# A change to a kernel

A Trainium2 kernel in raw Bass. Each change is traced through the code before it is run; then its result is given, and at the end why.

## The inputs

The reference program's inputs, by name, type and shape:

~~~text
x: float32 [32, 128, 128]
ctx_1024: float32 [32, 128, 128]
mask_BxS2_bf0: bool [32, 128]
g_xattn: float32 [1]
g_ffn: float32 [1]
L0_xattn_Wq: float32 [128, 1024]
L0_xattn_Wk: float32 [128, 1024]
L0_xattn_Wv: float32 [128, 1024]
L0_xattn_Wo: float32 [1024, 128]
L0_xattn_bo: float32 [128]
L0_ffn_W_fc: float32 [512, 128]
L0_ffn_b_fc: float32 [512]
L0_ffn_A_fc: float32 [16, 128]
L0_ffn_B_fc: float32 [512, 16]
L0_ffn_W_proj: float32 [128, 512]
L0_ffn_b_proj: float32 [128]
L0_ffn_A_proj: float32 [16, 512]
L0_ffn_B_proj: float32 [128, 16]
~~~

## The kernel

This version passes the check below. Parts that the changes do not touch are left out, as marked.

~~~python
from contextlib import ExitStack
import concourse.bass as bass
import concourse.mybir as mybir
import numpy as np
F32 = mybir.dt.float32
F32R = mybir.dt.float32r
ALU = mybir.AluOpType
ACT = mybir.ActivationFunctionType
AX = mybir.AxisListType
P = 128
BATCHES, HEADS, DH = 32, 16, 64
INNER = HEADS * DH
FF, RANK = 512, 16
CHUNKS = FF // P
FEATS = INNER // P
SCALE = DH ** -0.5
EPS = 1e-5
BIG = 2.0 ** 127
FMAX = float(np.finfo(np.float32).max)
QMAX = 127.0
LORA_SCALE = 2.0
ROUND = 12582912.0
PAIRS = BATCHES // 2
BODY = 4
LEAD = 2
LOOPS = 4
LAST = BODY * LOOPS
GROUPS = BATCHES // 4
JOBS = [("qk", 0), ("qk", 1), ("v", 0), ("qk", 2), ("qk", 3), ("v", 1)]
LAST_JOBS = [("v", 0), ("v", 1)]
FIRST_JOBS = [("v", 0), ("v", 1), ("qk", 0), ("qk", 1), ("qk", 2), ("qk", 3)]
def there(i, c, end=BATCHES, per=BODY):
    return not isinstance(i, int) or 0 <= per * i + c < end
def pair_there(i, c, ahead):
    return there(i, c // 2 + ahead, PAIRS, BODY // 2)
def jobs_of(i, c):
    if isinstance(i, int) and BODY * i + c == 0:
        return FIRST_JOBS
    return JOBS if pair_there(i, c, 1) else LAST_JOBS if there(i, c) else []
def build(nc, x, ctx, mask, g_xattn, g_ffn, Wq, Wk, Wv, Wo, bo, W_fc, b_fc, A_fc, B_fc, W_proj,
          b_proj, A_proj, B_proj, out):
    st = ExitStack()
    with st:
        def sb(name, shape, dt=F32):
            return st.enter_context(nc.sbuf_tensor(name, shape, dt))
        def sem(name):
            return st.enter_context(nc.semaphore(name))
        X = sb("X", [P, BATCHES * P])
        CT = sb("CT", [P, BATCHES * P])
        maskb = sb("maskb", [P, BATCHES * P], mybir.dt.uint8)
        ident = sb("ident", [P, P])
# ... lines 52 to 54 left out
        tT_hi = sb("tT_hi", [P, 2, 4 * P], F32R)
        tT_lo = sb("tT_lo", [P, 2, 4 * P], F32R)
        qk = sb("qk", [P, 2, FEATS, 2, 2 * P])
# ... lines 58 to 68 left out
        Wq_hi = sb("Wq_hi", [P, INNER], F32R)
        Wq_lo = sb("Wq_lo", [P, INNER], F32R)
# ... lines 71 to 91 left out
        Wq_raw, Wk_raw = (prob[:, n, 0:8].rearrange("p h j -> p (h j)") for n in range(2))
        Wv_raw = probT[:, 0:8].rearrange("p h j -> p (h j)")
        hid = v[:, :].rearrange("p a b (f t) -> p a (b f) t", f=2)
        xn2 = (xn[:, :].rearrange("p a t -> p (a t)"), CT[:, 0:4 * P])
        A0, A1, A2, A3, T0, T1, O0, O1 = (
            st.enter_context(nc.psum_tensor(n, [P, 512], F32))
            for n in ("A0", "A1", "A2", "A3", "T0", "T1", "O0", "O1"))
        A, T, O = (A0, A1, A2, A3), (T0, T1), (O0, O1)
        FIRST_BANKS = (A0, A1, A2, A3, O0, O1, T1, T0)
        TURN_1 = O0
        TURN_X = (O1, O1, O1, O0, O1, O0, O1, O0)
        (ld_wq0, ld_wq1, ld_wk0, ld_wk1, ld_x0, ld_x1, ld_x2, ld_c0, ld_c1, ld_c2, ld_mask0, ld_mask, ld_wv0,
         ld_wv1, ld_wo, ld_bias, ld_gate, ld_ffn, ld_lora) = (sem(n) for n in (
             "ld_wq0", "ld_wq1", "ld_wk0", "ld_wk1", "ld_x0", "ld_x1", "ld_x2", "ld_c0", "ld_c1", "ld_c2",
             "ld_mask0", "ld_mask", "ld_wv0", "ld_wv1", "ld_wo", "ld_bias", "ld_gate", "ld_ffn",
             "ld_lora"))
# ... lines 108 to 113 left out
        (c0_hi, c0_lo, qk0_dve) = (sem(n) for n in ("c0_hi", "c0_lo", "qk0_dve"))
# ... lines 115 to 129 left out
        HALF = INNER // 2
        def place(j, e):
            return 4 * (2 * (j // 4) + e) + j % 4
        @block.sync
        def _(sp):
            maskb_v = mask.rearrange("(a b) j -> a (b j)", a=1)
            sp.dma_start(CT[:, 0:2 * P], ctx[:, 0:2 * P]).then_inc(ld_c0, 16)
            sp.dma_start(Wk_raw[:, 0:HALF], Wk[:, 0:HALF]).then_inc(ld_wk0, 16)
            sp.dma_start(Wq_raw[:, HALF:], Wq[:, HALF:]).then_inc(ld_wq1, 16)
            sp.dma_start(maskb[:, 0:4 * P], maskb_v[:, 0:4 * P].to_broadcast([P, 4 * P]))\
                .then_inc(ld_mask0, 16)
            sp.dma_start(Wv_raw[:, 0:HALF], Wv[:, 0:HALF]).then_inc(ld_wv0, 16)
            sp.dma_start(CT[:, 2 * P:4 * P], ctx[:, 2 * P:4 * P]).then_inc(ld_c1, 16)
            sp.dma_start(gates[:, 0:1], g_xattn.rearrange("(a b) -> a b", a=1)
                         .to_broadcast([P, 1])).then_inc(ld_gate, 16)
            sp.dma_start(gates[:, 1:2], g_ffn.rearrange("(a b) -> a b", a=1)
                         .to_broadcast([P, 1])).then_inc(ld_gate, 16)
            sp.dma_start(gbias[:, 0, :], bo.rearrange("(a b) -> a b", a=1)
                         .to_broadcast([P, P])).then_inc(ld_bias, 16)
            sp.dma_start(gbias[:, 1, :], b_proj.rearrange("(a b) -> a b", a=1)
                         .to_broadcast([P, P])).then_inc(ld_bias, 16)
            sp.dma_start(CT[:, 4 * P:], ctx[:, 4 * P:]).then_inc(ld_c2, 16)
            sp.dma_start(Wo_sb[:, :, :], Wo.rearrange("p (q d) -> p q d", d=P)).then_inc(ld_wo, 16)
            sp.dma_start(X[:, 6 * P:], x[:, 6 * P:]).then_inc(ld_x2, 16)
            sp.dma_start(maskb[:, 4 * P:], maskb_v[:, 4 * P:].to_broadcast([P, (BATCHES - 4) * P]))\
                .then_inc(ld_mask, 16)
            sp.dma_start(Wf[:, 0, :], W_fc).then_inc(ld_ffn, 16)
            sp.dma_start(Wf[:, 1, :], W_proj).then_inc(ld_ffn, 16)
            sp.dma_start(Afc[:, :], A_fc).then_inc(ld_lora, 16)
            sp.dma_start(Apr[:, :], A_proj).then_inc(ld_lora, 16)
            sp.dma_start(BfcT[:, :], B_fc).then_inc(ld_lora, 16)
            sp.dma_start(BprT[:, :], B_proj).then_inc(ld_lora, 16)
            sp.dma_start(bfc[:, :], b_fc).then_inc(ld_lora, 16)
            for c in range(GROUPS - 1):
                sp.wait_ge(f_out, c + 1)
                sp.dma_start(out[:, 4 * c * P:(4 * c + 4) * P], X[:, 4 * c * P:(4 * c + 4) * P])\
                    .then_inc(stored, 16)
            for n in range(2):
                b = BATCHES - 4 + 2 * n
                sp.wait_ge(f_out, GROUPS + n)
                sp.dma_start(out[:, b * P:(b + 2) * P], X[:, b * P:(b + 2) * P]).then_inc(stored, 16)
            sp.wait_ge(stored, 16 * (GROUPS + 1))
        @block.gpsimd
        def _(pool):
            pool.memset(ident[:, :], 0.0).then_inc(ident_set, 1)
            pool.memset(causal[:, :], 0.0).then_inc(consts_set, 1)
            pool.memset(power[:, :], -0.5).then_inc(consts_set, 1)
# ... lines 177 to 182 left out
            pool.wait_ge(consts_set, 3)
            def pair_rstd(i, c):
                pool.wait_ge(ln_stats, 5 * (2 * i + c) + 5)
                mv = meanvar[:, 2 * (c % 2):2 * (c % 2) + 2, 1]
                pool.tensor_tensor(rstd[:, 2 * (c % 2):2 * (c % 2) + 2], mv, power[:, 0:2], ALU.pow)\
                    .then_inc(ln_rstd, 1)
            def pair_resid(i, c):
                pool.wait_ge(ln_done, 2 * i + c + 1)
                xp = X_b[:, bass.ds(4 * i + 2 * c, 2), :]
                pool.tensor_tensor(xp, xp, gbias[:, 0:1, :].to_broadcast([P, 2, P]), ALU.add)\
                    .then_inc(resid_done, 1)
            def normalise(i, c, g):
                pool.wait_ge(inv_done, 4 * (4 * i + c) + g + 1)
                pr = prob[:, c % 2, 4 * g:4 * g + 4, :]
                pool.tensor_tensor(pr, pr, invsum[:, c % 2, 4 * g:4 * g + 4].unsqueeze(2)
                                   .to_broadcast([P, 4, P]), ALU.mult).then_inc(prob_done, 1)
            def ctx_split(i, c):
                if c >= 2:
                    pool.wait_ge(v_done, 4 * (2 * i + c - 1))
                keys, of = (slice(None), c % 2, slice(2 * P, 4 * P)), bass.ds((4 * i + 2 * c) * P, 2 * P)
                pool.tensor_copy(tT_hi[keys], CT[:, of]).then_inc(ctx_hi, 1)
                pool.wait_ge(ctx_hi, 2 * i + c)
                pool.sem_inc(pool_passed, 1)
                pool.tensor_tensor(tT_lo[keys], CT[:, of], tT_hi[keys].bitcast(F32), ALU.subtract)\
                    .then_inc(ctx_lo, 1)
            def slot(i, c):
                if there(i, c - 1):
                    normalise(i, c - 1, 3)
                ahead = c % 2 == 1 and pair_there(i, c, 2)
                if ahead:
                    pair_rstd(i, c // 2 + 2)
                if there(i, c):
                    for g in range(3):
                        normalise(i, c, g)
                if ahead:
                    pair_resid(i, c // 2 + 2)
                    ctx_split(i, c // 2 + 2)
            def wk_split():
                pool.wait_ge(w_hi, 2)
                pool.tensor_tensor(Wk_lo[:, HALF:], Wk_raw[:, HALF:], Wk_hi[:, HALF:].bitcast(F32),
                                   ALU.subtract).then_inc(wk_lo1, 1)
            def wv_split(n):
                pool.wait_ge(wv_hi, n + 1)
                cut = slice(HALF * n, HALF * n + HALF)
                pool.tensor_tensor(Wv_lo[:, cut], Wv_raw[:, cut], Wv_hi[:, cut].bitcast(F32),
                                   ALU.subtract).then_inc(wv_lo, 1)
            def gate_biases():
                pool.wait_ge(gates_ready, 1)
                pool.wait_ge(ld_bias, 32)
                pool.tensor_tensor(gbias[:, :, :], gbias[:, :, :],
                                   gates[:, :].unsqueeze(2).to_broadcast([P, 2, P]), ALU.mult)\
                    .then_inc(gbias_ready, 1)
                pool.wait_ge(gbias_ready, 1)
            pair_rstd(0, 0)
            wk_split()
            pool.wait_ge(ld_c1, 16)
            ctx_split(0, 1)
            pair_rstd(0, 1)
            wv_split(0)
            wv_split(1)
            slot(0, 0)
            gate_biases()
            pair_resid(0, 0)
            pair_resid(0, 1)
# ... lines 247 to 251 left out
            def group_rstd(c):
                pool.wait_ge(f_stats, 5 * c + 5)
                pool.tensor_tensor(rstd[:, :], meanvar[:, :, 1], power[:, :], ALU.pow)\
                    .then_inc(f_rstd, 1)
            def group_resid(c):
                pool.wait_ge(f_norm, c + 1)
                xg = X_b[:, 4 * c:4 * c + 4, :]
                pool.tensor_tensor(xg, xg, gbias[:, 1:2, :].to_broadcast([P, 4, P]), ALU.add)\
                    .then_inc(f_resid, 1)
            def weight_1_lo():
                pool.wait_ge(w1_hi_ready, 1)
                pool.tensor_tensor(W1_lo[:, :], Wt[:, 0, :], W1_hi[:, :].bitcast(F32), ALU.subtract)\
                    .then_inc(w12_ready, 1)
            def weight_2():
                pool.wait_ge(wprep, 14)
                pool.tensor_tensor(W2T[:, :, :].rearrange("p c d -> p (c d)"), Wt[:, 1, :],
                                   gates[:, 1:2].to_broadcast([P, FF]), ALU.mult).then_inc(w12_ready, 1)
# ... lines 269 to 277 left out
            for c in range(3, GROUPS):
                group_rstd(c)
                group_resid(c)
        @block.scalar
        def _(act):
            act.dma_start(X[:, 0:2 * P], x[:, 0:2 * P]).then_inc(ld_x0, 16)
            act.dma_start(Wk_raw[:, HALF:], Wk[:, HALF:]).then_inc(ld_wk1, 16)
            act.dma_start(Wq_raw[:, 0:HALF], Wq[:, 0:HALF]).then_inc(ld_wq0, 16)
            act.dma_start(X[:, 2 * P:6 * P], x[:, 2 * P:6 * P]).then_inc(ld_x1, 16)
            act.dma_start(Wv_raw[:, HALF:], Wv[:, HALF:]).then_inc(ld_wv1, 16)
            def weights_hi(hi, raw, n, loaded, scale=1.0):
                cut = slice(HALF * n, HALF * n + HALF)
                act.wait_ge(loaded, 16)
                return act.activation(hi[:, cut], raw[:, cut], ACT.Copy, scale=scale)
            def turn_hi(i, c, bank):
                act.wait_ge(turn_done, 2 * i + c + 1)
                act.activation(tT_hi[:, c % 2, 0:2 * P], bank[:, 0:2 * P], ACT.Copy).then_inc(thi_done, 1)
            def qk_copy(i, c, j, bank):
                act.wait_ge(qk_done, FEATS * (2 * i + c) + j + 1)
                act.activation(qk[:, c % 2, j], bank[:, :].rearrange("p (a t) -> p a t", a=2),
                               ACT.Copy).then_inc(qk_out, 1)
            def exps(i, c, g):
                act.wait_ge(masked_done, 4 * (4 * i + c) + g + 1)
                for h in range(4 * g, 4 * g + 4):
                    e = act.activation(prob[:, c % 2, h, :], prob[:, c % 2, h, :], ACT.Exp,
                                       bias=rowmin[:, c % 2, h:h + 1], scale=-1.0,
                                       accum_out=rowsum[:, c % 2, h:h + 1])
                e.then_inc(exp_done, 1)
            def probT_copy(i, c, g):
                act.wait_ge(turned_done, 4 * (4 * i + c) + g + 1)
                if c >= 1:
                    act.wait_ge(heads_done, 2 * (4 * i + c))
                act.activation(probT[:, 4 * g:4 * g + 4, :], T0[:, :].rearrange("p (h j) -> p h j", h=4),
                               ACT.Copy).then_inc(probT_act, 1)
            def jobs(i, c, some):
                for n in some if pair_there(i, c, 1) else ():
                    kind, which = jobs_of(i, c)[n]
                    if kind == "qk":
                        qk_copy(i, c // 2 + 1, 4 * (c % 2) + which, A[n % 4])
            def slot(i, c, filler=None):
                if there(i, c - 1):
                    exps(i, c - 1, 3)
                    probT_copy(i, c - 1, 0)
                first = isinstance(i, int) and 4 * i + c == 0
                if there(i, c):
                    exps(i, c, 0)
                if first:
                    turn_hi(0, 1, TURN_1)
                if there(i, c - 1) and not pair_there(i, c, 1):
                    probT_copy(i, c - 1, 2)
                if there(i, c):
                    exps(i, c, 1)
                if there(i, c - 1) and pair_there(i, c, 1):
                    probT_copy(i, c - 1, 2)
                if filler:
                    filler()
                jobs(i, c, (0, 1) if not first else (2, 3, 4, 5))
                if there(i, c):
                    exps(i, c, 2)
                jobs(i, c, (3, 4) if not first else ())
                if c % 2 == 1 and pair_there(i, c, 2):
                    turn_hi(i, c // 2 + 2, A2)
            weights_hi(Wk_hi, Wk_raw, 0, ld_wk0).then_inc(w_hi, 1)
            weights_hi(Wk_hi, Wk_raw, 1, ld_wk1).then_inc(w_hi, 1)
            act.wait_ge(turn_done, 1)
            act.activation(tT_hi[:, 0, 0:2 * P], T1[:, 0:2 * P], ACT.Copy).then_inc(thi_done, 1)
            weights_hi(Wq_hi, Wq_raw, 0, ld_wq0, -SCALE).then_inc(w_hi, 1)
            weights_hi(Wq_hi, Wq_raw, 1, ld_wq1, -SCALE).then_inc(w_hi, 1)
            for j in range(0, FEATS, 2):
                act.wait_ge(qk_done, j + 1)
                act.activation(qk[:, 0, j], FIRST_BANKS[j][:, :].rearrange("p (a t) -> p a t", a=2),
                               ACT.Copy).then_inc(qk_out, 2)
                if j < 4:
                    weights_hi(Wv_hi, Wv_raw, j // 2, (ld_wv0, ld_wv1)[j // 2]).then_inc(wv_hi, 1)
            act.wait_ge(ld_gate, 32)
            act.activation(gates[:, :], gates[:, :], ACT.Tanh).then_inc(gates_ready, 1)
            for c in range(LEAD):
                slot(0, c)
            with act.Fori(0, LOOPS) as i:
                for c in range(LEAD, LEAD + BODY):
                    slot(i, c)
            def weight_1_hi():
                act.wait_ge(wprep, 13)
                act.activation(W1_hi[:, :], Wt[:, 0, :], ACT.Copy).then_inc(w1_hi_ready, 1)
            def turned_hi(c):
                act.wait_ge(f_turned, c + 1)
                act.activation(tT_hi[:, c % 2], TURN_X[c][:, :], ACT.Copy).then_inc(f_hi, 1)
            def gelu(c, f):
                act.wait_ge(f_up, 4 * c + f + 1)
                if c >= 2:
                    act.wait_ge(f_down, c - 1)
                act.activation(hid[:, c % 2, f], A[f][:, :], ACT.Gelu, bias=bfc[:, f:f + 1])\
                    .then_inc(f_gelu, 1)
# ... lines 371 to 380 left out
        def _(dve):
            def pair_stats(i, c):
                k = 5 * (2 * i + c)
                for r in range(2):
                    dve.bn_stats(stats[:, 2 * (c % 2) + r, :],
                                 X[:, bass.ds((4 * i + 2 * c + r) * P, P)]).then_inc(ln_stats, 1)
                dve.wait_ge(ln_stats, k + 2)
                dve.sem_inc(passed, 1)
                for r in range(2):
                    s = 2 * (c % 2) + r
                    dve.bn_aggr(meanvar[:, s, :], stats[:, s, :]).then_inc(ln_stats, 1)
                dve.wait_ge(ln_stats, k + 4)
                mv = meanvar[:, 2 * (c % 2):2 * (c % 2) + 2, 1]
                dve.tensor_scalar(mv, mv, EPS, None, ALU.add).then_inc(ln_stats, 1)
            def pair_norm(i, c):
                dve.wait_ge(ln_rstd, 2 * i + c + 1)
                if c >= 2:
                    dve.wait_ge(turn_done, 2 * i + c - 1)
                for r in range(2):
                    s = 2 * (c % 2) + r
                    n = dve.tensor_scalar(xn[:, c % 2, P * r:P * r + P],
                                          X[:, bass.ds((4 * i + 2 * c + r) * P, P)],
                                          meanvar[:, s, 0:1], rstd[:, s:s + 1],
                                          ALU.subtract, ALU.mult)
                n.then_inc(ln_done, 1)
            def turn_lo(i, c, bank):
                dve.wait_ge(thi_done, 2 * i + c + 1)
                dve.tensor_tensor(tT_lo[:, c % 2, 0:2 * P], bank[:, 0:2 * P],
                                  tT_hi[:, c % 2, 0:2 * P].bitcast(F32), ALU.subtract)\
                    .then_inc(tlo_done, 1)
            def v_copy(i, c, w, bank):
                dve.wait_ge(v_done, 4 * (2 * i + c) + w + 1)
                dve.tensor_copy(v[:, c % 2, w // 2, 512 * (w % 2):512 * (w % 2) + 512], bank[:, :])\
                    .then_inc(v_out, 1)
            def values_copy(i, c, which):
                v_copy(i, c // 2, 2 * (c % 2) + which, A[jobs_of(i, c).index(("v", which)) % 4])
            def batch_bias(i, c):
                if c >= 2 or not isinstance(i, int):
                    dve.wait_ge(masked_done, 4 * (4 * i + c - 2) + 4)
                dve.scalar_tensor_tensor(out=bias[:, c % 2, :],
                                         in0=maskb[:, bass.ds((4 * i + c) * P, P)], scalar=BIG,
                                         in1=causal[:, :], op0=ALU.mult, op1=ALU.max)\
                    .then_inc(bias_done, 1)
            def mask_max(i, c, g):
                if g == 0:
                    dve.wait_ge(bias_done, 4 * i + c + 1)
                dve.wait_ge(scores_done, 4 * (4 * i + c) + g + 1)
                if c >= 2:
                    dve.wait_ge(turned_done, 4 * (4 * i + c - 2) + g + 1)
                dve.sem_inc(passed, 1)
                for n in range(4):
                    h = 4 * g + n
                    m = dve.tensor_tensor_reduce(prob[:, c % 2, h, :], A[g][:, n * P:n * P + P],
                                                 bias[:, c % 2, :], 1.0, FMAX, ALU.add, ALU.min,
                                                 rowmin[:, c % 2, h:h + 1])
                m.then_inc(masked_done, 1)
            def inverse(i, c, g):
                dve.wait_ge(exp_done, 4 * (4 * i + c) + g + 1)
                cut = slice(4 * g, 4 * g + 4)
                dve.reciprocal(invsum[:, c % 2, cut], rowsum[:, c % 2, cut]).then_inc(inv_done, 1)
            def probT_copy(i, c, g):
                dve.wait_ge(turned_done, 4 * (4 * i + c) + g + 1)
                if c >= 1:
                    dve.wait_ge(heads_done, 2 * (4 * i + c))
                dve.tensor_copy(probT[:, 4 * g:4 * g + 4, :], T1[:, :].rearrange("p (h j) -> p h j", h=4))\
                    .then_inc(probT_dve, 1)
            def headT_copy(i, c, o):
                dve.wait_ge(heads_done, 2 * (4 * i + c) + o + 1)
                if c >= 1:
                    dve.wait_ge(y_done, 4 * i + c)
                dve.tensor_copy(headT[:, 512 * o:512 * o + 512], O[o][:, :]).then_inc(headT_done, 1)
            def add_y(i, c):
                dve.wait_ge(y_done, 4 * i + c + 1)
                dve.wait_ge(resid_done, 2 * i + c // 2 + 1)
                xb = X[:, bass.ds((4 * i + c) * P, P)]
                dve.tensor_tensor(xb, O0[:, 0:P], xb, ALU.add).then_inc(x_done, 1)
            def slot(i, c, filler=None):
                first = isinstance(i, int) and 4 * i + c == 0
                if there(i, c - 2):
                    headT_copy(i, c - 2, 0)
                    headT_copy(i, c - 2, 1)
                if there(i, c):
                    mask_max(i, c, 0)
                    if first:
                        pair_norm(0, 1)
                    mask_max(i, c, 1)
                if there(i, c - 1):
                    inverse(i, c - 1, 3)
                if there(i, c - 1):
                    probT_copy(i, c - 1, 1)
                if there(i, c):
                    mask_max(i, c, 2)
                    if first:
                        turn_lo(0, 1, TURN_1)
                    mask_max(i, c, 3)
                if there(i, c + 1):
                    batch_bias(i, c + 1)
                if there(i, c):
                    inverse(i, c, 0)
                if c % 2 == 1 and pair_there(i, c, 2):
                    pair_norm(i, c // 2 + 2)
                if there(i, c - 2) and pair_there(i, c, 1):
                    add_y(i, c - 2)
                if there(i, c - 1):
                    probT_copy(i, c - 1, 3)
                if there(i, c - 2) and not pair_there(i, c, 1):
                    add_y(i, c - 2)
                soon = first or not pair_there(i, c, 1)
                if there(i, c):
                    values_copy(i, c, 0)
                    if soon:
                        values_copy(i, c, 1)
                    inverse(i, c, 1)
                if filler:
                    filler()
                if c % 2 == 0 and pair_there(i, c, 2):
                    pair_stats(i, c // 2 + 2)
                if there(i, c):
                    inverse(i, c, 2)
                if there(i, c) and not soon:
                    values_copy(i, c, 1)
                if c % 2 == 1 and pair_there(i, c, 2):
                    turn_lo(i, c // 2 + 2, A2)
            def wq_split(n):
                dve.wait_ge(w_hi, n + 3)
                cut = slice(HALF * n, HALF * n + HALF)
                dve.scalar_tensor_tensor(out=Wq_lo[:, cut], in0=Wq_raw[:, cut], scalar=-SCALE,
                                         in1=Wq_hi[:, cut].bitcast(F32), op0=ALU.mult,
                                         op1=ALU.subtract).then_inc(wq_lo, 1)
            def wk_split():
                dve.wait_ge(w_hi, 1)
                dve.tensor_tensor(Wk_lo[:, 0:HALF], Wk_raw[:, 0:HALF], Wk_hi[:, 0:HALF].bitcast(F32),
                                  ALU.subtract).then_inc(wk_lo0, 1)
            def first_qk_copy(j):
                dve.wait_ge(qk_done, j + 1)
                dve.tensor_copy(qk[:, 0, j], FIRST_BANKS[j][:, :].rearrange("p (a t) -> p a t", a=2))\
                    .then_inc(qk0_dve, 1)
            dve.wait_ge(ld_x0, 16)
            pair_stats(0, 0)
            dve.wait_ge(ld_c0, 16)
            dve.tensor_copy(tT_hi[:, 0, 2 * P:], CT[:, 0:2 * P]).then_inc(c0_hi, 1)
            dve.wait_ge(c0_hi, 1)
            dve.tensor_tensor(tT_lo[:, 0, 2 * P:], CT[:, 0:2 * P], tT_hi[:, 0, 2 * P:].bitcast(F32),
                              ALU.subtract).then_inc(c0_lo, 1)
            pair_norm(0, 0)
            wk_split()
            dve.wait_ge(thi_done, 1)
            dve.tensor_tensor(tT_lo[:, 0, 0:2 * P], T1[:, 0:2 * P], tT_hi[:, 0, 0:2 * P].bitcast(F32),
                              ALU.subtract).then_inc(tlo_done, 1)
            dve.wait_ge(consts_set, 3)
            dve.wait_ge(ld_mask0, 16)
            batch_bias(0, 0)
            wq_split(0)
            wq_split(1)
            dve.wait_ge(ld_x1, 16)
            pair_stats(0, 1)
            first_qk_copy(1)
            first_qk_copy(3)
            first_qk_copy(5)
            first_qk_copy(7)
            def gate_wo():
                dve.wait_ge(gates_ready, 1)
                dve.wait_ge(ld_wo, 16)
                dve.tensor_scalar(Wo_sb[:, :, :], Wo_sb[:, :, :], gates[:, 0:1], None, ALU.mult)\
                    .then_inc(wo_ready, 1)
            def weight_range(n):
                dve.wait_ge(ld_ffn, 32)
                dve.tensor_reduce(wabs[:, n:n + 1], Wf[:, n, :], AX.X, ALU.max,
                                  apply_absolute_value=True).then_inc(wprep, 1)
            def weight_max():
                dve.wait_ge(wmax_turned, 1)
                dve.tensor_reduce(wmax[:, :], O1[0:2, 0:P], AX.X, ALU.max).then_inc(wprep, 1)
                dve.wait_ge(wprep, 3)
                dve.tensor_copy(wrow[:, :], wmax[:, 0:1].to_broadcast([2, P])).then_inc(wprep, 1)
            def weight_scale():
                dve.wait_ge(wmax_turned, 2)
                dve.tensor_scalar(wscale[:, 0:2], O1[:, 0:2], 1.0 / QMAX, None, ALU.mult)\
                    .then_inc(wprep, 1)
                dve.wait_ge(wprep, 5)
                dve.reciprocal(wscale[:, 2:4], wscale[:, 0:2]).then_inc(wprep, 1)
# ... lines 561 to 577 left out
            def add_lora(n):
                dve.wait_ge(wprep, 12)
                dve.wait_ge(lora_ready, n + 1)
                dve.scalar_tensor_tensor(out=Wt[:, n, :], in0=O1[:, :], scalar=LORA_SCALE,
                                         in1=Wt[:, n, :], op0=ALU.mult, op1=ALU.add)\
                    .then_inc(wprep, 1)
            def group_stats(c):
                k = 5 * c
                for b in range(4):
                    s = dve.bn_stats(stats[:, b, :], X[:, (4 * c + b) * P:(4 * c + b + 1) * P])
                    s.then_inc(f_stats, 1) if b in (1, 3) else None
                dve.wait_ge(f_stats, k + 2)
                dve.sem_inc(passed, 1)
# ... lines 591 to 608 left out
            def turned_lo(c):
                dve.wait_ge(f_hi, c + 1)
                dve.tensor_tensor(tT_lo[:, c % 2], TURN_X[c][:, :], tT_hi[:, c % 2].bitcast(F32),
                                  ALU.subtract).then_inc(f_lo, 1)
# ... lines 613 to 623 left out
            def filler(b):
                if b in (18, 19):
                    weight_range(b - 18)
                if b == 20:
                    weight_max()
                if b == 21:
                    weight_scale()
                if b in (22, 23):
                    quantise(b - 22)
                if b in (24, 25):
                    add_lora(b - 24)
                if b == 27:
                    dve.wait_ge(x_done, 4)
                    group_stats(0)
                if b == 28:
                    group_norm(0)
                if b == 29:
                    dve.wait_ge(x_done, 8)
                    group_stats(1)
                if b == 30:
                    group_norm(1)
                if b == 31:
                    turned_lo(0)
                    dve.wait_ge(x_done, 12)
                    group_stats(2)
                if b == 32:
                    turned_lo(1)
                    group_norm(2)
# ... lines 652 to 662 left out
        def _(pe):
            def split3(dst, w_hi, w_lo, m_hi, m_lo):
                pe.matmul(dst, w_hi, m_hi, start=True, stop=False)
                pe.matmul(dst, w_hi, m_lo, start=False, stop=False)
                return pe.matmul(dst, w_lo, m_hi, start=False, stop=True)
            def turn(i, c, bank):
                pe.wait_ge(ln_done, 2 * i + c + 1)
                for r in range(2):
                    m = pe.transpose(bank[:, r * P:r * P + P], xn[:, c % 2, r * P:r * P + P], ident[:, :])
                m.then_inc(turn_done, 1)
            def project_qk(i, c, j, bank):
                cut = slice(j * P, j * P + P)
                split3(bank[:, 0:2 * P], Wq_hi[:, cut], Wq_lo[:, cut],
                       tT_hi[:, c % 2, 0:2 * P], tT_lo[:, c % 2, 0:2 * P])
                split3(bank[:, 2 * P:4 * P], Wk_hi[:, cut], Wk_lo[:, cut],
                       tT_hi[:, c % 2, 2 * P:4 * P], tT_lo[:, c % 2, 2 * P:4 * P]).then_inc(qk_done, 1)
            def project_v(i, c, w, bank):
                keys = slice((2 + w // 2) * P, (3 + w // 2) * P)
                cols = slice(512 * (w % 2), 512 * (w % 2) + 512)
                split3(bank[:, :], tT_hi[:, c % 2, keys], tT_lo[:, c % 2, keys],
                       Wv_hi[:, cols], Wv_lo[:, cols]).then_inc(v_done, 1)
            def job(i, c, n):
                (kind, which), r, b = jobs_of(i, c)[n], c % 2, 4 * i + c
                first = isinstance(i, int) and b == 0
                pair = c // 2 + (kind == "qk")
                if n < 4:
                    pe.wait_ge(masked_done, 4 * b + n + 1)
                elif first:
                    pe.wait_ge(v_out, n - 3)
                else:
                    pe.wait_ge(qk_out, FEATS * (2 * i + c // 2 + 1) + 4 * r + n - 3)
                if kind == "qk":
                    if which == 0:
                        pe.wait_ge(tlo_done, 2 * i + pair + 1)
                        pe.wait_ge(ctx_lo, 2 * i + pair)
                    project_qk(i, pair, 4 * r + which, A[n % 4])
                else:
                    if first:
                        pe.wait_ge(wv_lo, which + 1)
                    project_v(i, pair, 2 * r + which, A[n % 4])
            def scores(i, c):
                r, par = c % 2, c // 2 % 2
                first = isinstance(i, int) and 4 * i + c == 0
                if first:
                    pe.wait_ge(qk_out, 4)
                    pe.wait_ge(qk0_dve, 2)
                elif pair_there(i, c - 1, 1):
                    pe.wait_ge(qk_out, FEATS * (2 * i + (c - 1) // 2 + 1) + 4 * ((c - 1) % 2) + 4)
                    pe.wait_ge(v_out, 2 * (4 * i + c))
                else:
                    pe.wait_ge(v_out, 2 * (4 * i + c))
                    pe.wait_ge(masked_done, 4 * (4 * i + c))
                q = slice(r * P, r * P + P)
                for j in range(FEATS):
                    if j == 4 and first:
                        pe.wait_ge(qk_out, FEATS)
                        pe.wait_ge(qk0_dve, 4)
                    elif j == 4 and r == 0 and pair_there(i, c - 1, 2):
                        pe.wait_ge(tlo_done, 2 * i + c // 2 + 2)
                    for e in range(2):
                        rows = slice(DH * e, DH * e + DH)
                        m = pe.matmul(A[2 * (j // 4) + e][:, j % 4 * P:j % 4 * P + P],
                                      qk[rows, par, j, 0, q], qk[rows, par, j, 1, q],
                                      start=True, stop=True)
                        if j % 4 == 3:
                            m.then_inc(scores_done, 1)
            def turn_probs(i, c, g):
                b = 4 * i + c
                pe.wait_ge(prob_done, 4 * b + g + 1)
                if not (isinstance(i, int) and b == 0) or g >= 2:
                    pe.wait_ge((probT_act, probT_dve)[g % 2], 2 * b + g // 2)
                for n in range(4):
                    t = pe.transpose(T[g % 2][:, n * P:n * P + P], prob[:, c % 2, 4 * g + n, :],
                                     ident[:, :])
                t.then_inc(turned_done, 1)
            def attend(i, c, o1_read):
                b = 4 * i + c
                par, r = c // 2 % 2, c % 2
                pe.wait_ge(v_out, 4 * (2 * i + c // 2) + 2 * r + 2)
                if not (isinstance(i, int) and b == 0):
                    pe.wait_ge(headT_done, 2 * b)
# ... lines 744 to 746 left out
                for j in range(FEATS):
# ... lines 748 to 754 left out
                    if j % 4 == 3:
                        m.then_inc(heads_done, 1)
            def project(i, c, part=range(FEATS)):
                b = 4 * i + c
                pe.wait_ge(headT_done, 2 * b + 2)
# ... lines 760 to 764 left out
                if FEATS - 1 in part:
                    m.then_inc(y_done, 1)
            filler_read = {20: (wprep, 3), 21: (wprep, 5), 24: (wprep, 13), 25: (wprep, 14),
                           31: (f_lo, 1), 32: (f_lo, 2)}
            def slot(i, c, filler=None):
                jobs = pair_there(i, c, 1)
                if there(i, c):
                    scores(i, c)
                if there(i, c - 1):
                    turn_probs(i, c - 1, 0)
                    turn_probs(i, c - 1, 1)
                early = 2 if there(i, c - 1) and not there(i, c - 2) else 0
                for n in range(early):
                    job(i, c, n)
                if there(i, c - 2) and jobs:
                    project(i, c - 2)
                if filler:
                    pe.wait_ge(headT_done, 2 * (4 * i + c - 2) + 2)
                    filler()
                if there(i, c - 2) and not jobs:
                    project(i, c - 2, range(FEATS // 2) if there(i, c - 1) else range(FEATS))
                if there(i, c - 1):
                    turn_probs(i, c - 1, 2)
                    turn_probs(i, c - 1, 3)
                    if not jobs:
                        project(i, c - 2, range(FEATS // 2, FEATS))
                    if not there(i, c):
                        ups(0, range(2, CHUNKS))
                if there(i, c):
                    for n in range(early, len(jobs_of(i, c))):
                        job(i, c, n)
                        if isinstance(i, int) and 4 * i + c == 0 and n == 0:
                            turn(0, 1, TURN_1)
                if c % 2 == 1 and pair_there(i, c, 2):
                    pe.wait_ge(v_out, 2 * (4 * i + c) + 1)
                    turn(i, c // 2 + 2, A2)
                if there(i, c - 1):
                    attend(i, c - 1, filler_read.get(4 * i + c) if filler else None)
            def first_turn(bank):
                for r in range(2):
                    m = pe.transpose(bank[:, r * P:r * P + P], xn[:, 0, r * P:r * P + P], ident[:, :])
                m.then_inc(turn_done, 1)
            def first_project(W_hi, W_lo, j, at, part=range(3)):
                cut, t = slice(j * P, j * P + P), slice(at, at + 2 * P)
                w, m = (W_hi, W_hi, W_lo), (tT_hi, tT_lo, tT_hi)
                for n in part:
                    s = pe.matmul(FIRST_BANKS[j][:, t], w[n][:, cut], m[n][:, 0, t],
                                  start=(n == 0), stop=(n == 2))
                return s
            def warm(n):
                for _ in range(n):
                    pe.matmul(T1[:, 0:P], ident[:, :], ident[:, :], start=True, stop=True)
            pe.wait_ge(ident_set, 2)
            warm(12)
            pe.wait_ge(c0_lo, 1)
            pe.wait_ge(w_hi, 1)
            for j in range(4):
                first_project(Wk_hi, Wk_lo, j, 2 * P, range(2))
            pe.wait_ge(ln_done, 1)
            first_turn(T1)
            pe.wait_ge(wk_lo0, 1)
            for j in range(4):
                first_project(Wk_hi, Wk_lo, j, 2 * P, range(2, 3))
            pe.wait_ge(wk_lo1, 1)
            for j in range(4, FEATS):
                if j == 6:
                    pe.wait_ge(tlo_done, 1)
                first_project(Wk_hi, Wk_lo, j, 2 * P)
            for j in range(FEATS):
                if j % 4 == 0:
                    pe.wait_ge(wq_lo, j // 4 + 1)
                first_project(Wq_hi, Wq_lo, j, 0).then_inc(qk_done, 1)
            for c in range(LEAD):
                slot(0, c)
            with pe.Fori(0, LOOPS) as i:
                for c in range(LEAD, LEAD + BODY):
                    slot(i, c)
            def lora_ba(n):
                pe.wait_ge(ld_lora, 80)
# ... lines 844 to 850 left out
            def turn_range():
                pe.wait_ge(wprep, 2)
                pe.transpose(O1[0:2, 0:P], wabs[:, :], ident[:, :]).then_inc(wmax_turned, 1)
            def turn_max():
                pe.wait_ge(wprep, 4)
                pe.transpose(O1[:, 0:2], wrow[:, :], ident[0:2, 0:2]).then_inc(wmax_turned, 1)
            def turn_x(c):
                pe.wait_ge(f_norm, c + 1)
                if c == 3:
                    pe.wait_ge(x_done, BATCHES)
                elif c > 0:
                    pe.wait_ge(f_lo, c if c < 3 else c - 1)
                for b in range(4):
                    t = pe.transpose(TURN_X[c][:, b * P:b * P + P], xn2[c % 2][:, b * P:b * P + P],
                                     ident[:, :])
                t.then_inc(f_turned, 1)
            def ups(c, part=range(CHUNKS)):
# ... lines 868 to 870 left out
                for f in part:
                    if c == 0:
                        pe.wait_ge(masked_done, 4 * (BATCHES - 1) + f + 1)
                        pe.wait_ge(v_out, 2 * BATCHES)
                    else:
                        pe.wait_ge(f_gelu, 4 * (c - 1) + f + 1)
                    split3(A[f][:, :], W1_hi[:, f * P:f * P + P], W1_lo[:, f * P:f * P + P],
                           tT_hi[:, c % 2], tT_lo[:, c % 2]).then_inc(f_up, 1)
            def downs(c):
                pe.wait_ge(f_gelu, 4 * c + 4)
# ... lines 881 to 911 left out
_INS = ["x", "ctx_1024", "mask_BxS2_bf0", "g_xattn", "g_ffn", "L0_xattn_Wq", "L0_xattn_Wk",
# ... lines 913 to 925 left out
    elif name in ("L0_ffn_W_fc", "L0_ffn_B_fc", "L0_ffn_B_proj"):
        a = a.T
    return np.ascontiguousarray(a)
def kernel(**inputs):
# ... lines 930 to 933 left out
    for name in _INS:
        a = lay(name, np.asarray(inputs[name]))
        arrays[f"in_{name}"] = a
        args.append(nc.dram_tensor(f"in_{name}", a.shape, mybir.dt.from_np(a.dtype),
                                   kind="ExternalInput").ap())
    args.append(nc.dram_tensor("out", (P, BATCHES * P), F32, kind="ExternalOutput").ap())
# ... lines 940 to 943 left out
~~~

## The check

Each version is built for the chip and then run in the instruction-level simulator with its race detector on. The run must end, and the outputs must be finite and agree with the reference within bounds. A version can fail by a data race, a semaphore race, a deadlock, NaN or inf, wrong values, a read of memory that it has not written, or a refusal by the build. The simulator fills memory that was never written with NaN and refuses most reads of bytes that still belong to an earlier tile.

## Change 1, to the kernel above

~~~diff
--- before.py
+++ after.py
@@ -27,8 +27,8 @@
 LAST = BODY * LOOPS
 GROUPS = BATCHES // 4
 JOBS = [("qk", 0), ("qk", 1), ("v", 0), ("qk", 2), ("qk", 3), ("v", 1)]
+FIRST_JOBS = [("qk", 0), ("qk", 1), ("qk", 2), ("qk", 3)]
 LAST_JOBS = [("v", 0), ("v", 1)]
-FIRST_JOBS = [("v", 0), ("v", 1), ("qk", 0), ("qk", 1), ("qk", 2), ("qk", 3)]
 def there(i, c, end=BATCHES, per=BODY):
     return not isinstance(i, int) or 0 <= per * i + c < end
 def pair_there(i, c, ahead):
@@ -97,8 +97,8 @@
             st.enter_context(nc.psum_tensor(n, [P, 512], F32))
             for n in ("A0", "A1", "A2", "A3", "T0", "T1", "O0", "O1"))
         A, T, O = (A0, A1, A2, A3), (T0, T1), (O0, O1)
-        FIRST_BANKS = (A0, A1, A2, A3, O0, O1, T1, T0)
-        TURN_1 = O0
+        FIRST_BANKS = (O0, O1, T0, T1, A2, A3, O0, O1)
+        FIRST_TURN, TURN_1, FIRST_V = A0, T1, (T0, O0)
         TURN_X = (O1, O1, O1, O0, O1, O0, O1, O0)
         (ld_wq0, ld_wq1, ld_wk0, ld_wk1, ld_x0, ld_x1, ld_x2, ld_c0, ld_c1, ld_c2, ld_mask0, ld_mask, ld_wv0,
          ld_wv1, ld_wo, ld_bias, ld_gate, ld_ffn, ld_lora) = (sem(n) for n in (
@@ -135,7 +135,7 @@
             maskb_v = mask.rearrange("(a b) j -> a (b j)", a=1)
             sp.dma_start(CT[:, 0:2 * P], ctx[:, 0:2 * P]).then_inc(ld_c0, 16)
             sp.dma_start(Wk_raw[:, 0:HALF], Wk[:, 0:HALF]).then_inc(ld_wk0, 16)
-            sp.dma_start(Wq_raw[:, HALF:], Wq[:, HALF:]).then_inc(ld_wq1, 16)
+            sp.dma_start(Wk_raw[:, HALF:], Wk[:, HALF:]).then_inc(ld_wk1, 16)
             sp.dma_start(maskb[:, 0:4 * P], maskb_v[:, 0:4 * P].to_broadcast([P, 4 * P]))\
                 .then_inc(ld_mask0, 16)
             sp.dma_start(Wv_raw[:, 0:HALF], Wv[:, 0:HALF]).then_inc(ld_wv0, 16)
@@ -218,7 +218,7 @@
                     pair_resid(i, c // 2 + 2)
                     ctx_split(i, c // 2 + 2)
             def wk_split():
-                pool.wait_ge(w_hi, 2)
+                pool.wait_ge(w_hi, 3)
                 pool.tensor_tensor(Wk_lo[:, HALF:], Wk_raw[:, HALF:], Wk_hi[:, HALF:].bitcast(F32),
                                    ALU.subtract).then_inc(wk_lo1, 1)
             def wv_split(n):
@@ -235,9 +235,10 @@
                 pool.wait_ge(gbias_ready, 1)
             pair_rstd(0, 0)
             wk_split()
+            pair_rstd(0, 1)
+            pool.wait_ge(ln_done, 2)
             pool.wait_ge(ld_c1, 16)
             ctx_split(0, 1)
-            pair_rstd(0, 1)
             wv_split(0)
             wv_split(1)
             slot(0, 0)
@@ -281,8 +282,8 @@
         @block.scalar
         def _(act):
             act.dma_start(X[:, 0:2 * P], x[:, 0:2 * P]).then_inc(ld_x0, 16)
-            act.dma_start(Wk_raw[:, HALF:], Wk[:, HALF:]).then_inc(ld_wk1, 16)
             act.dma_start(Wq_raw[:, 0:HALF], Wq[:, 0:HALF]).then_inc(ld_wq0, 16)
+            act.dma_start(Wq_raw[:, HALF:], Wq[:, HALF:]).then_inc(ld_wq1, 16)
             act.dma_start(X[:, 2 * P:6 * P], x[:, 2 * P:6 * P]).then_inc(ld_x1, 16)
             act.dma_start(Wv_raw[:, HALF:], Wv[:, HALF:]).then_inc(ld_wv1, 16)
             def weights_hi(hi, raw, n, loaded, scale=1.0):
@@ -319,10 +320,8 @@
                     exps(i, c - 1, 3)
                     probT_copy(i, c - 1, 0)
                 first = isinstance(i, int) and 4 * i + c == 0
-                if there(i, c):
+                if there(i, c) and not first:
                     exps(i, c, 0)
-                if first:
-                    turn_hi(0, 1, TURN_1)
                 if there(i, c - 1) and not pair_there(i, c, 1):
                     probT_copy(i, c - 1, 2)
                 if there(i, c):
@@ -331,17 +330,17 @@
                     probT_copy(i, c - 1, 2)
                 if filler:
                     filler()
-                jobs(i, c, (0, 1) if not first else (2, 3, 4, 5))
+                jobs(i, c, (0, 1, 2, 3) if first else (0, 1))
                 if there(i, c):
                     exps(i, c, 2)
-                jobs(i, c, (3, 4) if not first else ())
+                jobs(i, c, () if first else (3, 4))
                 if c % 2 == 1 and pair_there(i, c, 2):
                     turn_hi(i, c // 2 + 2, A2)
             weights_hi(Wk_hi, Wk_raw, 0, ld_wk0).then_inc(w_hi, 1)
+            act.wait_ge(turn_done, 1)
+            act.activation(tT_hi[:, 0, 0:2 * P], FIRST_TURN[:, 0:2 * P], ACT.Copy).then_inc(thi_done, 1)
+            weights_hi(Wq_hi, Wq_raw, 0, ld_wq0, -SCALE).then_inc(w_hi, 1)
             weights_hi(Wk_hi, Wk_raw, 1, ld_wk1).then_inc(w_hi, 1)
-            act.wait_ge(turn_done, 1)
-            act.activation(tT_hi[:, 0, 0:2 * P], T1[:, 0:2 * P], ACT.Copy).then_inc(thi_done, 1)
-            weights_hi(Wq_hi, Wq_raw, 0, ld_wq0, -SCALE).then_inc(w_hi, 1)
             weights_hi(Wq_hi, Wq_raw, 1, ld_wq1, -SCALE).then_inc(w_hi, 1)
             for j in range(0, FEATS, 2):
                 act.wait_ge(qk_done, j + 1)
@@ -349,6 +348,8 @@
                                ACT.Copy).then_inc(qk_out, 2)
                 if j < 4:
                     weights_hi(Wv_hi, Wv_raw, j // 2, (ld_wv0, ld_wv1)[j // 2]).then_inc(wv_hi, 1)
+            turn_hi(0, 1, TURN_1)
+            exps(0, 0, 0)
             act.wait_ge(ld_gate, 32)
             act.activation(gates[:, :], gates[:, :], ACT.Tanh).then_inc(gates_ready, 1)
             for c in range(LEAD):
@@ -413,7 +414,9 @@
                 dve.tensor_copy(v[:, c % 2, w // 2, 512 * (w % 2):512 * (w % 2) + 512], bank[:, :])\
                     .then_inc(v_out, 1)
             def values_copy(i, c, which):
-                v_copy(i, c // 2, 2 * (c % 2) + which, A[jobs_of(i, c).index(("v", which)) % 4])
+                bank = FIRST_V[which] if isinstance(i, int) and 4 * i + c == 0 \
+                    else A[jobs_of(i, c).index(("v", which)) % 4]
+                v_copy(i, c // 2, 2 * (c % 2) + which, bank)
             def batch_bias(i, c):
                 if c >= 2 or not isinstance(i, int):
                     dve.wait_ge(masked_done, 4 * (4 * i + c - 2) + 4)
@@ -460,18 +463,17 @@
                     headT_copy(i, c - 2, 0)
                     headT_copy(i, c - 2, 1)
                 if there(i, c):
-                    mask_max(i, c, 0)
+                    if not first:
+                        mask_max(i, c, 0)
+                    mask_max(i, c, 1)
                     if first:
-                        pair_norm(0, 1)
-                    mask_max(i, c, 1)
+                        turn_lo(0, 1, TURN_1)
                 if there(i, c - 1):
                     inverse(i, c - 1, 3)
                 if there(i, c - 1):
                     probT_copy(i, c - 1, 1)
                 if there(i, c):
                     mask_max(i, c, 2)
-                    if first:
-                        turn_lo(0, 1, TURN_1)
                     mask_max(i, c, 3)
                 if there(i, c + 1):
                     batch_bias(i, c + 1)
@@ -502,7 +504,7 @@
                 if c % 2 == 1 and pair_there(i, c, 2):
                     turn_lo(i, c // 2 + 2, A2)
             def wq_split(n):
-                dve.wait_ge(w_hi, n + 3)
+                dve.wait_ge(w_hi, 2 * n + 2)
                 cut = slice(HALF * n, HALF * n + HALF)
                 dve.scalar_tensor_tensor(out=Wq_lo[:, cut], in0=Wq_raw[:, cut], scalar=-SCALE,
                                          in1=Wq_hi[:, cut].bitcast(F32), op0=ALU.mult,
@@ -525,17 +527,19 @@
             pair_norm(0, 0)
             wk_split()
             dve.wait_ge(thi_done, 1)
-            dve.tensor_tensor(tT_lo[:, 0, 0:2 * P], T1[:, 0:2 * P], tT_hi[:, 0, 0:2 * P].bitcast(F32),
-                              ALU.subtract).then_inc(tlo_done, 1)
+            dve.tensor_tensor(tT_lo[:, 0, 0:2 * P], FIRST_TURN[:, 0:2 * P],
+                              tT_hi[:, 0, 0:2 * P].bitcast(F32), ALU.subtract).then_inc(tlo_done, 1)
+            wq_split(0)
+            dve.wait_ge(ld_x1, 16)
+            pair_stats(0, 1)
+            wq_split(1)
+            first_qk_copy(1)
+            first_qk_copy(3)
+            pair_norm(0, 1)
             dve.wait_ge(consts_set, 3)
             dve.wait_ge(ld_mask0, 16)
             batch_bias(0, 0)
-            wq_split(0)
-            wq_split(1)
-            dve.wait_ge(ld_x1, 16)
-            pair_stats(0, 1)
-            first_qk_copy(1)
-            first_qk_copy(3)
+            mask_max(0, 0, 0)
             first_qk_copy(5)
             first_qk_copy(7)
             def gate_wo():
@@ -683,12 +687,9 @@
                        Wv_hi[:, cols], Wv_lo[:, cols]).then_inc(v_done, 1)
             def job(i, c, n):
                 (kind, which), r, b = jobs_of(i, c)[n], c % 2, 4 * i + c
-                first = isinstance(i, int) and b == 0
                 pair = c // 2 + (kind == "qk")
                 if n < 4:
                     pe.wait_ge(masked_done, 4 * b + n + 1)
-                elif first:
-                    pe.wait_ge(v_out, n - 3)
                 else:
                     pe.wait_ge(qk_out, FEATS * (2 * i + c // 2 + 1) + 4 * r + n - 3)
                 if kind == "qk":
@@ -697,27 +698,18 @@
                         pe.wait_ge(ctx_lo, 2 * i + pair)
                     project_qk(i, pair, 4 * r + which, A[n % 4])
                 else:
-                    if first:
-                        pe.wait_ge(wv_lo, which + 1)
                     project_v(i, pair, 2 * r + which, A[n % 4])
-            def scores(i, c):
+            def scores(i, c, half=range(FEATS)):
                 r, par = c % 2, c // 2 % 2
-                first = isinstance(i, int) and 4 * i + c == 0
-                if first:
-                    pe.wait_ge(qk_out, 4)
-                    pe.wait_ge(qk0_dve, 2)
-                elif pair_there(i, c - 1, 1):
-                    pe.wait_ge(qk_out, FEATS * (2 * i + (c - 1) // 2 + 1) + 4 * ((c - 1) % 2) + 4)
+                if half[0] == 0 and not (isinstance(i, int) and 4 * i + c == 0):
+                    if pair_there(i, c - 1, 1):
+                        pe.wait_ge(qk_out, FEATS * (2 * i + (c - 1) // 2 + 1) + 4 * ((c - 1) % 2) + 4)
+                    else:
+                        pe.wait_ge(masked_done, 4 * (4 * i + c))
                     pe.wait_ge(v_out, 2 * (4 * i + c))
-                else:
-                    pe.wait_ge(v_out, 2 * (4 * i + c))
-                    pe.wait_ge(masked_done, 4 * (4 * i + c))
                 q = slice(r * P, r * P + P)
-                for j in range(FEATS):
-                    if j == 4 and first:
-                        pe.wait_ge(qk_out, FEATS)
-                        pe.wait_ge(qk0_dve, 4)
-                    elif j == 4 and r == 0 and pair_there(i, c - 1, 2):
+                for j in half:
+                    if j == 4 and r == 0 and c > 0 and pair_there(i, c - 1, 2):
                         pe.wait_ge(tlo_done, 2 * i + c // 2 + 2)
                     for e in range(2):
                         rows = slice(DH * e, DH * e + DH)
@@ -731,6 +723,8 @@
                 pe.wait_ge(prob_done, 4 * b + g + 1)
                 if not (isinstance(i, int) and b == 0) or g >= 2:
                     pe.wait_ge((probT_act, probT_dve)[g % 2], 2 * b + g // 2)
+                elif g == 0:
+                    pe.wait_ge(v_out, 1)
                 for n in range(4):
                     t = pe.transpose(T[g % 2][:, n * P:n * P + P], prob[:, c % 2, 4 * g + n, :],
                                      ident[:, :])
@@ -768,7 +762,7 @@
                            31: (f_lo, 1), 32: (f_lo, 2)}
             def slot(i, c, filler=None):
                 jobs = pair_there(i, c, 1)
-                if there(i, c):
+                if there(i, c) and not (isinstance(i, int) and 4 * i + c == 0):
                     scores(i, c)
                 if there(i, c - 1):
                     turn_probs(i, c - 1, 0)
@@ -793,8 +787,6 @@
                 if there(i, c):
                     for n in range(early, len(jobs_of(i, c))):
                         job(i, c, n)
-                        if isinstance(i, int) and 4 * i + c == 0 and n == 0:
-                            turn(0, 1, TURN_1)
                 if c % 2 == 1 and pair_there(i, c, 2):
                     pe.wait_ge(v_out, 2 * (4 * i + c) + 1)
                     turn(i, c // 2 + 2, A2)
@@ -813,27 +805,42 @@
                 return s
             def warm(n):
                 for _ in range(n):
-                    pe.matmul(T1[:, 0:P], ident[:, :], ident[:, :], start=True, stop=True)
+                    pe.matmul(A1[:, 0:P], ident[:, :], ident[:, :], start=True, stop=True)
             pe.wait_ge(ident_set, 2)
             warm(12)
+            pe.wait_ge(ln_done, 1)
+            first_turn(FIRST_TURN)
             pe.wait_ge(c0_lo, 1)
             pe.wait_ge(w_hi, 1)
             for j in range(4):
                 first_project(Wk_hi, Wk_lo, j, 2 * P, range(2))
-            pe.wait_ge(ln_done, 1)
-            first_turn(T1)
             pe.wait_ge(wk_lo0, 1)
             for j in range(4):
                 first_project(Wk_hi, Wk_lo, j, 2 * P, range(2, 3))
+            pe.wait_ge(tlo_done, 1)
+            pe.wait_ge(wq_lo, 1)
+            for j in range(4):
+                first_project(Wq_hi, Wq_lo, j, 0).then_inc(qk_done, 1)
             pe.wait_ge(wk_lo1, 1)
             for j in range(4, FEATS):
                 if j == 6:
-                    pe.wait_ge(tlo_done, 1)
+                    pe.wait_ge(qk_out, 2)
+                if j == 7:
+                    pe.wait_ge(qk0_dve, 1)
                 first_project(Wk_hi, Wk_lo, j, 2 * P)
-            for j in range(FEATS):
-                if j % 4 == 0:
-                    pe.wait_ge(wq_lo, j // 4 + 1)
+            pe.wait_ge(qk_out, 4)
+            pe.wait_ge(qk0_dve, 2)
+            scores(0, 0, range(4))
+            pe.wait_ge(wq_lo, 2)
+            for j in range(4, FEATS):
                 first_project(Wq_hi, Wq_lo, j, 0).then_inc(qk_done, 1)
+            turn(0, 1, TURN_1)
+            pe.wait_ge(qk_out, FEATS)
+            pe.wait_ge(qk0_dve, 4)
+            scores(0, 0, range(4, FEATS))
+            for n in range(2):
+                pe.wait_ge(wv_lo, n + 1)
+                project_v(0, 0, n, FIRST_V[n])
             for c in range(LEAD):
                 slot(0, c)
             with pe.Fori(0, LOOPS) as i:
~~~

### Trace

1. Hunks in order.
- FIRST_JOBS becomes four qk jobs.
- FIRST_BANKS becomes O0,O1,T0,T1,A2,A3,O0,O1. FIRST_TURN is A0, TURN_1 is T1 and FIRST_V is (T0,O0).
- The Wk half 1 load moves to sp, and the Wq half 1 load to act.
- Pool: `wk_split` waits `w_hi` 3. `pair_rstd(0, 1)` moves earlier, and `ln_done` 2 is awaited before `ctx_split(0, 1)`.
- Act: `w_hi` order becomes Wk0, Wq0, Wk1, Wq1. `turn_hi(0, 1)` and `exps(0, 0, 0)` leave slot 0 and follow the qk copies. First jobs are 0 to 3.
- DVE: `values_copy` uses FIRST_V. `mask_max(0,0,0)` and `pair_norm(0,1)` go before the slots. `wq_split` waits 2n+2.
- PE: `job` loses its first branches, `scores` is split by `half`, `turn_probs` gains `v_out` 1, and the prologue is reordered.

2. `w_hi` counts. Act increments for Wk0 (1), Wq0 (2), Wk1 (3), Wq1 (4). DVE `wk_split` waits 1, `wq_split(0)` waits 2, `wq_split(1)` waits 4, and Pool `wk_split` waits 3. PE reads Wk_hi half 0 after `w_hi` 1, half 1 after `wk_lo1`, and Wq_hi halves after `wq_lo` 1 and 2. Each wait covers its bytes, and only act increments. The moved loads keep their own semaphores, ld_wk1 and ld_wq1.

3. Prologue progress. PE runs warm on A1, waits `ln_done` 1, and turns into A0. DVE `pair_norm(0, 0)` needs only Pool `pair_rstd(0,0)`, so this proceeds. Act then has `turn_done` 1 and gives `thi_done` 1. DVE subtracts, giving `tlo_done` 1, then `wq_lo` 1 after `w_hi` 2. PE projects Wk j 0..3 and Wq j 0..3, bringing `qk_done` to 4.

4. Do banks O0 and O1 get reused too early? For j=6 `pe.wait_ge(qk_out, 2)`: act's j=0 copy of O0 adds 2. For j=7 `qk0_dve` 1: DVE's first copy is j=1, from O1. Both banks are drained. DVE reaches that copy after `wq_split(1)`, which needs act's Wq1 cast, and act does that before its copy loop. No circle.

5. Accumulation in a shared bank. Wk fills columns 256..511 with a finished three-matmul group, then Wq starts in columns 0..255. The Trainium skill's PSUM page says a first matmul clears bits over the bank, not data, so finished Wk sums survive. In the interleaved part (n 0,1 then n 2) the four groups lie in four banks. In j 4..7 Wk groups also finish before Wq.

6. First half of scores. PE waits `qk_out` 4 and `qk0_dve` 2, so j 0..3 are copied to `qk`. It writes A0 and A1. A0 was the turn bank: act's read precedes `thi_done` 1 and DVE's read precedes `tlo_done` 1, which PE has awaited. A1 held only warm results from PE itself. `scores_done` reaches 1 and 2.

7. `mask_max(0,0,0)` writes prob[:,0,0:4], which is Wq_raw columns 0..511. Is Wq_raw still being read? Act's read is closed by `w_hi` 2, which DVE awaited. DVE's own `wq_split(0)` is closed through `wq_lo` 1, Wq projections, `qk_done`, copies, scores and `scores_done` 1. Group 1 overwrites columns 512..1023. Its readers ended before `w_hi` 4 and `wq_lo` 2, and PE awaited the latter before the second half; for group 1 DVE's `wq_split(1)` precedes `first_qk_copy(3)`, whose `qk0_dve` 2 gates scores. Bias comes from `batch_bias(0, 0)` with `bias_done` 1 awaited.

8. DVE and PE circularity. `mask_max(0,0,0)` stands before `first_qk_copy(5)`. It needs the first half only, which needs DVE copies 1 and 3, already issued. PE then projects Wq 4..7, so `qk_done` reaches 8, DVE copies 5 and 7, and act copies 4 and 6.

9. `turn(0, 1, TURN_1)` writes T1, the j=3 bank, drained by `qk0_dve` 2. It waits `ln_done` 2. `pair_norm(0, 1)` needs `ln_rstd` 2 from Pool, which follows `wk_split` (`w_hi` 3) and `ln_stats` 10. `pair_stats(0, 1)` precedes it on DVE. Pool's new `ln_done` 2 wait depends on DVE copies 1 and 3, which need no later Pool work. This settles without a loop.

10. Second half of scores writes A2 and A3, the banks of j=4 and 5. `qk_out` 8 and `qk0_dve` 4 mean all copies are finished. `project_v` n=0 goes to T0 (j=2, copied by `qk_out` 4), n=1 to O0 (j=6, copied by `qk_out` 8). `wv_lo` n+1 follows `wv_hi`, which act increments inside its loop before `turn_hi`; Pool gets there after `ctx_split(0, 1)`.

11. Slot 0. Act: `turn_hi(0, 1)` sees `turn_done` 2, then `exps(0,0,0)` sees `masked_done` 1. DVE runs `mask_max` 1, then `turn_lo(0, 1)` with `thi_done` 2, ordering the two T1 reads. PE `job(0,0,0)` waits `masked_done` 1, `tlo_done` 2 and `ctx_lo` 1, and writes A0. Jobs 1..3 wait masks 2..4. Act copies A[n] with `qk_done` 9..12, raising `qk_out` to 12. `exp_done` still rises in order g=0..3.

12. The removed v waits in `job`. V now sits in T0 and O0, so A banks need only the mask waits. `scores(0,1)` waits `qk_out` 8+0+4=12 and `v_out` 2, matching four copies and two values copies. All four A banks are therefore drained.

13. Slot 1. `turn_probs(0,0,0)` writes T0 after `v_out` 1. `turn_probs(0,0,1)` writes T1; is the turn still read there? PE awaited `tlo_done` 2 in job 0. `attend(0,0)` waits `v_out` 2 before O0, whose v was read, and O1 was read by `qk0_dve` 4. Its inner lines are left out. Wv_raw in probT is overwritten only after `turned_done`, later than PE's `wv_lo` 2.

14. Middle and last trips. For symbolic i the `scores` branches give the same waits as before; `c > 0` holds for c 2..5, and half defaults to all eight. The last trips have non-first arguments, so the set of waits does not change. For b=1, JOBS is untouched and n=4 waits `qk_out` 13.

15. Left-out lines (`gate_wo`'s caller among them) need `gates_ready`, now after `exps(0, 0, 0)`. That depends on DVE only up to `first_qk_copy(7)`, all before any slot. Operands are legal: ScalarE and VectorE read PSUM, Pool touches SBUF only.

16. Weighing. No fault was found in the printed lines. The riskiest new access is the early mask write over Wq_raw, closed by `scores_done` 1 behind `wq_lo` and `w_hi` 2. Next comes the reuse of T0 after v, by `turn_probs(0,0,0)`, behind `pe.wait_ge(v_out, 1)`. The forecast is that the version should pass.

Verdict before the run: it passes the check (chance of passing: 88 in 100).

### Result

The version passed the check. It also gave the right result on a Trainium2 chip.

## Why change 1 passed

A near version deadlocked:

~~~text
DeadlockException: Deadlock detected!
simulate(): machine quiescent with 24 timeline(s) still parked — deadlock:
  core 0 I-138: parked on SemWait { wait: SyncWait { sync_type: semaphore, id: 144, ant_name: Some("inv_done"), wait_mode: sem_ge_imm, wait_value: Some(4), wait_reg: None }, receive_overhead_ns: 35 }
  core 0 I-1532: parked on SemWait { wait: SyncWait { sync_type: semaphore, id: 141, ant_name: Some("scores_done"), wait_mode: sem_ge_imm, wait_value: Some(5), wait_reg: None }, receive_overhead_ns: 11 }
[cut]
~~~

From that version to this one:

~~~diff
--- before.py
+++ after.py
@@ -30,5 +30,4 @@
 FIRST_JOBS = [("qk", 0), ("qk", 1), ("qk", 2), ("qk", 3)]
 LAST_JOBS = [("v", 0), ("v", 1)]
-FIRST_JOBS = [("v", 0), ("v", 1), ("qk", 0), ("qk", 1), ("qk", 2), ("qk", 3)]
 def there(i, c, end=BATCHES, per=BODY):
     return not isinstance(i, int) or 0 <= per * i + c < end
~~~

The easiest place to break is the count of first-slot jobs, which two engines must read alike. PE runs `for n in range(early, len(jobs_of(i, c)))`. ScalarE copies by fixed positions, `jobs(i, c, (0, 1, 2, 3) if first else (0, 1))`, and its second call is empty for the first slot. `FIRST_JOBS = [("qk", 0), ("qk", 1), ("qk", 2), ("qk", 3)]` puts a qk job at each of the four positions. `qk_out` goes from 8 to 12, which `scores(0, 1)` awaits: 8 + 0 + 4.

In the near version the old six-entry list stood later and overrode this one. Positions 0 and 1 were then v jobs, which ScalarE skips, so it copied only two projections and `qk_out` stopped at 10. PE's waits for 9 and 10 at jobs 4 and 5 were met, so it reached `scores(0, 1)` and parked there, likely (the message is cut). The printed waits fit: I-1532 waits `scores_done` 5, which is `mask_max(0, 1, 0)` on VectorE; I-138 waits `inv_done` 4, `normalise(0, 0, 3)` on Pool, which needs `inverse(0, 0, 3)`, behind that mask. ScalarE would stop at `probT_copy(0, 0, 0)`, since `turn_probs` follows the scores.

The rule comes from code and message: a semaphore wait needs all its increments issued before anything that depends on the wait.

The trace in hindsight. The forecast was right. Steps 11 and 12 decide it: four copies take `qk_out` from 8 to 12, and `scores(0,1)` waits for exactly 12. The trace ranked the mask write over `Wq_raw` as riskiest; the near run shows that the list's length and order also carried a deadlock, which its count covered. Step 7's group 1 has a firmer closing line than issue order: `first_qk_copy(5)` waits `qk_done` 6, which PE reaches only after `wq_lo` 2. Step 13 (`attend`) and step 15 (the caller of `gate_wo`) touch left-out lines; the passing run, and the chip run, settle that those lines did no harm here.

To carry over. When a job list is shortened or reordered, check that every engine that walks it by position agrees on which entries it serves, and add up the semaphore to the value that the next wait needs.
